# A change to a kernel

A Trainium2 kernel in raw Bass. Each change is traced through the code before it is run; then its result is given, and at the end why.

## The kernel

This version passes the check below. Parts that the changes do not touch are left out, as marked.

~~~python
from contextlib import ExitStack
import concourse.bass as bass
from concourse import mybir
P = 128
B = 8
N = 512
T = N // P
HEADS = 8
GROUPS = 2
DH = 64
HPG = HEADS // GROUPS
INTER = 1408
IT = INTER // P
RANK = 8
EPS = 1e-5
EPS_RMS = 1e-8
# ... lines 17 to 22 stand in the diff
def tile_of(t, i):
    if isinstance(i, int):
        return t[:, i, :]
    return t[:, bass.ds(i, 1), :].rearrange("p a n -> p (a n)")
def rows_of(dram, b):
    if isinstance(b, int):
        return dram[b, :, :].rearrange("(t p) n -> p t n", p=P)
    return dram[bass.ds(b, 1), :, :].rearrange("a (t p) n -> p (a t) n", p=P)
def blocks_of(row):
# ... lines 32 to 34 left out
        last = nc.tensor.matmul(out, lhsT, rhs, start=(n == 0), stop=(n == len(pairs) - 1))
# ... lines 36 to 59 left out
def row_scales(nc, s, pool, mv, ve, rs, shift, exponent, step, at):
    nc.gpsimd.tensor_scalar(ve, mv[:, :, 1], EPS, None, ALU.add)
    nc.gpsimd.tensor_scalar(shift, mv[:, :, 0], -1.0, None, ALU.mult).then_inc(step, 1)
    pool.wait_ge(step, at + 1)
    nc.gpsimd.tensor_tensor(rs, ve, exponent, ALU.pow).then_inc(step, 1)
    pool.wait_ge(step, at + 2)
    return nc.gpsimd.tensor_tensor(shift, shift, rs, ALU.mult)
class FirstNorm:
    def __init__(self, nc, s, stack, name):
        def sb(what, shape):
            return stack.enter_context(nc.sbuf_tensor(f"{name}_{what}", shape, F32, side="right"))
        def sem(what):
            return s.stack.enter_context(nc.semaphore(f"{name}_{what}"))
        self.bn, self.mv = sb("bn", [P, T, 6]), sb("mv", [P, T, 2])
        self.ve, self.rs, self.shift = sb("ve", [P, T]), sb("rs", [P, T]), sb("shift", [P, T])
# ... lines 75 to 84 left out
    def row_scales(self, nc, s, pool):
        pool.wait_ge(self.stats, 1)
        row_scales(nc, s, pool, self.mv, self.ve[:, :], self.rs[:, :], self.shift[:, :],
                   s.minus_half[:, :], self.pool_step, 0).then_inc(self.scales, 1)
def attention_and_map(nc, s, resident, x_in, xt_in, factors, bias, x_out, attention_buffers, following):
    if True:
        def sb(name, shape, dt=F32):
            return resident.enter_context(nc.sbuf_tensor(name, shape, dt))
        def sem(name):
            return s.stack.enter_context(nc.semaphore("a0_" + name))
# ... lines 95 to 108 left out
        rs = sb("rs", [P, T])
        shift = sb("shift", [P, T])
# ... lines 111 to 134 left out
        score = [s.banks.enter_context(nc.psum_tensor(f"score{i}", [P, N], F32)) for i in range(2)]
        turned = [s.banks.enter_context(nc.psum_tensor(f"turned{i}", [P, N], F32)) for i in range(2)]
        context = [s.banks.enter_context(nc.psum_tensor(f"context{i}", [P, N], F32)) for i in range(T)]
# ... lines 138 to 155 left out
        def map_sem(name):
            return s.stack.enter_context(nc.semaphore("f0_" + name))
# ... lines 158 to 176 left out
        def _(sp):
# ... lines 178 to 188 left out
                    if b > 0:
                        sp.wait_ge(x_loaded, b * 16)
                    else:
                        sp.wait_ge(first_x_loaded[T - 1], 16)
                    load_x(b + 1)
                for h in range(2):
                    load_half(b, h)
                if b == 0:
                    sp.dma_start(s.factor_sum[:, :, :], rows_of(factors, 0)).then_inc(factor_loaded, 16)
# ... lines 198 to 206 stand in the diff
            def store_last():
                sp.wait_ge(m_added, B * T)
                sp.dma_start(rows_of(x_out, B - 1), s.x[:, (B - 1) * T:, :]).then_inc(stored[B - 1], 16)
            rest.store_last = store_last
        @block.gpsimd
        def _(pool):
            def scales_of(b):
                pool.wait_ge(stats, b + 1)
                nc.gpsimd.tensor_scalar(raw_eps[:, b % T, :], mv[:, :, 1], EPS, EPS, ALU.add, ALU.mult)
                row_scales(nc, s, pool, mv, ve[:, :], rs[:, :], shift[:, :], s.minus_half[:, :],
                           pool_step, b * 2).then_inc(scales, 1)
            def scaled_x(b, tiles):
                if tiles[0] == 0:
                    pool.wait_ge(scales, b + 1)
                for t in tiles:
                    if b > 0:
                        pool.wait_ge(xl_ready, (b - 1) * T + t + 1)
                    nc.gpsimd.tensor_scalar(x_scaled[:, t, :], s.x[:, b * T + t, :], rs[:, t:t + 1], 1.0,
# ... lines 225 to 319 left out
        def _(act):
            def hi_of_xn(b, p, t):
# ... lines 322 to 325 left out
                nc.scalar.activation(xh[p][:, t, :], s.x[:, b * T + t, :], ACT.Identity, bias=shift[:, t:t + 1],
                                     scale=rs[:, t:t + 1]).then_inc(xh_ready, 1)
# ... lines 328 to 467 left out
        def _(dve):
# ... lines 469 to 484 left out
            def lo_of_xn(b, p, t):
                dve.wait_ge(scaled_ready, b * T + t + 1)
                dve.wait_ge(xh_ready, b * T + t + 1)
                nc.vector.scalar_tensor_tensor(out=xl[p][:, t, :], in0=x_scaled[:, t, :], scalar=shift[:, t:t + 1],
# ... lines 489 to 494 left out
            def maximum(b, p, t):
# ... lines 496 to 498 left out
                nc.vector.reduce_max(neg_max[:, p * T + t:p * T + t + 1], score[t % 2][:, :], AX,
# ... lines 500 to 667 left out
            def attention_tile_stats(t):
                if t == 0:
                    dve.wait_ge(s.x_first_loaded, 16)
                tile = nc.vector.bn_stats(following.bn[:, t, :], s.x_pair[:, 0, t, :])
# ... lines 672 to 677 left out
            def map_body(b, p):
                for t in range(T):
                    map_lo(b, p, t)
                    if t < 2 and b < B - 1:
                        map_tile_stats(b + 1, 2 * t)
                        map_tile_stats(b + 1, 2 * t + 1)
                        if t == 1:
                            map_stats(b + 1)
                    if b == 7 and t < 2:
# ... lines 687 to 692 stand in the diff
                if b in (4, 5):
                    query_weights_lo(2 * (b - 4))
                    query_weights_lo(2 * (b - 4) + 1)
                if b in (4, 5):
                    attention_tile_stats(2 * (b - 4))
                    attention_tile_stats(2 * (b - 4) + 1)
                if b == 6:
                    key_value_weights_lo(0)
                    key_value_weights_lo(1)
# ... lines 702 to 705 left out
        def _(pe):
            def scores(b, p, t, first):
# ... lines 708 to 717 left out
                for k in range(T):
                    if first and t == 0:
                        pe.wait_ge(xl_ready, k + 1)
                    for l, r in ((xh, xh), (xl, xh), (xh, xl)):
                        own = nc.tensor.matmul(score[t % 2][:, t * P:], l[p][:, k, block_at(t)], r[p][:, k, t * P:],
                                               start=(k == 0 and l is xh and r is xh),
                                               stop=(k == T - 1 and r is xl))
                own.then_inc(scored, 1)
# ... lines 726 to 798 left out
def prepare(nc, s):
    s.identity = s.stack.enter_context(nc.sbuf_tensor("identity", [P, P], F32))
    s.minus_half = s.stack.enter_context(nc.sbuf_tensor("minus_half", [P, T], F32))
    s.minus_one = s.stack.enter_context(nc.sbuf_tensor("minus_one", [P, T], F32))
    s.eps_rms = s.stack.enter_context(nc.sbuf_tensor("eps_rms", [P, T], F32))
    s.waits_passed = s.stack.enter_context(nc.semaphore("waits_passed"))
    zeroed = s.stack.enter_context(nc.semaphore("identity_zeroed"))
# ... lines 806 to 819 left out
SUM_LAG = OUT_LAG + 2
NAMES = ["v", "q1", "q2", "q3", "h0", "h1", "wo0", "wo1", "h2", "h3", "wo2", "k", "wo3", "q0", "vt"]
SPLIT = [name for name in NAMES if name[0] != "w"]
OWN = ("v", "q1", "q2", "q3")
FIRST_STATS, FIRST_SCALES = (0, 1, 2, 2), (3, 4)
STATS = (16, 18, 21, 22)
SCALES = (31, 0)
H = (5, 6, 8, 11)
# ... lines 828 to 833 stand in the diff
    waiting = [(name, 1 if name[0] == "h" or name == "v" else 3 * T) for name in NAMES]
    at = room = 0
    for u in range(UNITS):
        shares.append([])
        room = min(room, 0) + (SHARE_BESIDE_OUT if (u - OUT_LAG) % T < 2 else SHARE if u < 6 * T else SHARE_AT_END)
        while waiting and room >= 0.5:
            name, count = waiting[0]
            cost = 2 if name[0] == "h" or name == "v" else 1
            i = NAMES.index(name)
            earliest = [end[n] + (2 if n[0] == "w" else 3) for n in NAMES[max(i - 2, 0):max(i - 1, 0)] if n in end]
            earliest += {"wo0": [CONVERT[-1] - UNITS + 2], "k": [end.get("h3", 0) + 3],
                         "h0": [H[0] + 2], "h1": [H[1] + 2], "h2": [H[2] + 2], "h3": [H[3] + 2]}.get(name, [])
# ... lines 846 to 855 left out
    assert not waiting
# ... lines 857 to 864 left out
assert max(END[name] + LAG.get(name, 2) for name in SPLIT) < UNITS
def side_at(b, name):
    return side_use(b, name) % 2
def side_use(b, name):
    if isinstance(b, int) and b <= 0:
        return AHEAD + b * len(SPLIT) + SPLIT.index(name)
    j = NAMES.index(name)
    if isinstance(b, int) and b >= B - 1 and name[0] == "w":
        missing = [n for n in NAMES[:j] if n in SPLIT and (b == B or n not in OWN)]
        j -= len(missing) + (AHEAD if b == B else 0)
    return b * len(NAMES) + (AHEAD - T + j)
def side_split(b, name):
    return b * len(SPLIT) + (AHEAD + SPLIT.index(name) + 1)
def side_works(u, first, last, drain):
    return [w for w in SHARES[u] if side_runs(w[0], first, last, drain)]
def side_done(u, first, last, drain, lag):
    return [name for name in NAMES if END[name] + min(lag, LAG.get(name, lag)) == u
            and side_runs(name, first, last, drain)]
def side_runs(name, first, last, drain):
# ... lines 884 to 889 stand in the diff
    s.prob = sb("prob", [P, T, N])
    s.total = sb("total", [P, T, N])
# ... lines 892 to 897 stand in the diff
        if when == "start":
            for dst, src in ((s.prob[:, :, :], wq_t), (s.total[:, :, :], wo_t),
                             (blocks_of(s.out_sum[:, 0, :]), wk_t), (blocks_of(s.out_sum[:, 1, :]), wv_t)):
                sp.dma_start(dst, src.rearrange("(k p) n -> p k n", p=P)).then_inc(s.w_loaded, 16)
            for dst, src in ((s.feature[:, 0, :], norm_scale), (s.feature[:, 1, :], split_scale)):
                sp.dma_start(dst, src).then_inc(s.w_loaded, 16)
        else:
            sp.dma_start(s.x_pair[:, 0, :, :], rows_of(x_in, 0)).then_inc(s.x_first_loaded, 16)
    return fetch
def attention_tensors(nc, s, stack):
    def sb(name, shape, dt=F32):
        return stack.enter_context(nc.sbuf_tensor("g_" + name, shape, dt))
# ... lines 910 to 917 left out
    g.h, g.xn = sb("h", [P, 2, N]), sb("xn", [P, 2, N])
    g.kh, g.kl = sb("kh", [P, 2, GROUPS, N], F32R), sb("kl", [P, 2, GROUPS, N], F32R)
    g.v = sb("v", [P, 2, T, GROUPS, 2 * DH], F32R)
    g.q = sb("q", [P, HEADS, N], F32R)
    g.pth, g.ptl = sb("pth", [P, 2, T, N], F32R), sb("ptl", [P, 2, T, N], F32R)
    g.woh, g.wol = sb("woh", [P, T, N], F32R), sb("wol", [P, T, N], F32R)
    g.v_lo_part = sb("v_lo_part", [DH, 2, N])
    g.v_turned = sb("v_turned", [P, N])
# ... lines 926 to 935 stand in the diff
    g.features_ready, g.wq_hi, g.wq_lo = sem("features_ready"), sem("wq_hi"), sem("wq_lo")
    g.wkv_hi, g.wkv_lo = sem("wkv_hi"), sem("wkv_lo")
    g.wo_hi, g.wo_lo = sem("wo_hi"), sem("wo_lo")
    return g
def grouped_attention(nc, s, x_in, x_out, fetch, norm_in, following):
    if True:
        def sem(name):
            return s.stack.enter_context(nc.semaphore("a1_" + name))
        own, rest = s.g, s.first_map
        wqh, wql, wkh, wkl, wvh, wvl = own.wqh, own.wql, own.wkh, own.wkl, own.wvh, own.wvl
        woh, wol, hth, htl, res, h, q = own.woh, own.wol, own.hth, own.htl, own.res, own.h, own.q
        kh, kl, v, pth, ptl, oh, ol = own.kh, own.kl, own.v, own.pth, own.ptl, own.oh, own.ol
# ... lines 948 to 953 stand in the diff
        neg_max, row_sum, inv_sum = own.neg_max, own.row_sum, own.inv_sum
        score, turned, output, side = s.score, s.turned, s.output, s.side
        x_loaded = [s.x_first_loaded, sem("x_loaded1")]
        res_loaded, stored = sem("res_loaded"), sem("stored")
        s.attended_stored = stored
        own_bn, stats, pool_step, scales = norm_in.own_bn, norm_in.stats, sem("pool_step"), sem("scales")
        h_ready, kept_ready, exponents_set = sem("h_ready"), sem("kept_ready"), sem("exponents_set")
        side_ready, side_hi, side_free = sem("side_ready"), sem("side_hi"), sem("side_free")
# ... lines 962 to 974 left out
        def _(sp):
            def store(b):
                if isinstance(b, int) and b == B - 1:
                    sp.wait_ge(last_added, T)
                else:
                    sp.wait_ge(added, (b + 2) * T)
                sp.dma_start(rows_of(x_out, b), res[:, :, :]).then_inc(stored, 16)
            def body(b, p, first, last):
                def load_x(b, p):
# ... lines 984 to 989 stand in the diff
                    sp.wait_ge(x_loaded[p], (b - p) * 8 + 16)
                    load_x(b + 2, p)
                if first:
                    repeat_k(-1, 1)
                    rest.store_last()
                if not first:
                    sp.wait_ge(stored, b * 16)
                    if b == 1:
                        sp.wait_ge(s.mixed_stored[5], 16)
                    sp.dma_start(res[:, :, :], rows_of(x_in, b - 1)).then_inc(res_loaded, 16)
# ... lines 1000 to 1007 stand in the diff
                sp.wait_ge(side_free, side_use(b, "k") + 1)
                for part in (kh, kl):
                    for g in range(GROUPS):
                        sp.dma_start(part[HALF[1 - g], 1 - p, g, :].bitcast(F32),
                                     part[HALF[g], 1 - p, g, :].bitcast(F32)).then_inc(k_repeated, 16)
            sp.sem_inc(stored, 16)
            written_out(body)
            sp.wait_ge(stored, B * 16)
# ... lines 1016 to 1018 left out
        def _(pool):
            pool.sem_inc(added, T)
            pool.sem_inc(ol_ready, T)
            def scales_of(b, p, part):
                at = b * 6
                if part == 0:
# ... lines 1025 to 1032 left out
                    nc.gpsimd.tensor_scalar(shift[:, :], mv[:, :, 0], -1.0, None, ALU.mult).then_inc(pool_step, 1)
# ... lines 1034 to 1037 left out
                    nc.gpsimd.tensor_tensor(shift[:, :], shift[:, :], power[:, 0, :], ALU.mult)
                elif part == 1:
                    nc.gpsimd.tensor_tensor(rms[:, :], power[:, 1, :], power[:, 0, :], ALU.mult).then_inc(pool_step, 1)
                    pool.wait_ge(pool_step, at + 3)
                    nc.gpsimd.tensor_tensor(rms[:, :], rms[:, :], s.eps_rms[:, :], ALU.add).then_inc(pool_step, 1)
                    pool.wait_ge(pool_step, at + 4)
                    nc.gpsimd.tensor_tensor(inv_rms[:, :], rms[:, :], s.minus_one[:, :],
                                            ALU.pow).then_inc(pool_step, 1)
                    pool.wait_ge(pool_step, at + 5)
                    nc.gpsimd.tensor_tensor(hs[:, :], power[:, 0, :], inv_rms[:, :], ALU.mult).then_inc(pool_step, 1)
                    nc.gpsimd.tensor_tensor(hshift[:, :], shift[:, :], inv_rms[:, :],
                                            ALU.mult).then_inc(scales, 1)
            def keep_scales(b, p):
# ... lines 1051 to 1054 left out
                nc.gpsimd.tensor_copy(kept[:, p, 1, :], shift[:, :]).then_inc(kept_ready, 1)
# ... lines 1056 to 1091 left out
            def output_weights_lo(k):
                pool.wait_ge(own.wo_hi, k + 1)
                nc.gpsimd.tensor_tensor(wol[:, k, :], total[:, k, :], woh[:, k, :].bitcast(F32),
                                        ALU.subtract).then_inc(own.wo_lo, 1)
            def step(b, p, u, first, last, drain):
                if u > 0 or not first:
                    if not drain or u == 0:
                        normalise(b * UNITS + u - 1, u + 3)
                if first and u - 1 in LAST_MAP:
                    rest.add(B - 1, LAST_MAP.index(u - 1))
                if first and u - 1 in OUTPUT_WEIGHTS:
                    output_weights_lo(OUTPUT_WEIGHTS.index(u - 1))
                for m, at in enumerate(CONVERT):
                    if at + 1 == u and not drain:
# ... lines 1106 to 1108 left out
                if u in RESIDUAL and not first:
                    residual(b - 1, 1 - p, RESIDUAL.index(u))
# ... lines 1111 to 1113 left out
                if u in ADD and not first and not drain:
                    add(b - 1, ADD.index(u))
                if not last and not drain:
                    if first and u in FIRST_SCALES:
                        scales_of(1, 1, FIRST_SCALES.index(u))
# ... lines 1119 to 1125 left out
                for u in range(UNITS):
                    step(b, p, u, first, last, False)
            written_out(body)
            for u in range(WO[-1] + 3):
                if u == WO[1]:
                    following.row_scales(nc, s, pool)
                step(B, 0, u, False, True, True)
        @block.scalar
        def _(act):
# ... lines 1135 to 1140 stand in the diff
                act.wait_ge(side_ready, side_use(b, name) + 1)
                src = side[side_at(b, name)]
                if name[0] == "h":
                    t = int(name[1])
                    last = nc.scalar.copy(hth[:, :, t * P:(t + 1) * P], blocks_of(src[:, :]))
                elif name[0] == "q":
                    m = int(name[1])
                    for e, half in enumerate(HALF):
                        last = nc.scalar.copy(q[half, 2 * m + e, :], src[half, :])
# ... lines 1150 to 1168 left out
            def output_weights_hi(k):
                if k == 0:
                    act.wait_ge(rest.mix_ready, B * T)
                nc.scalar.copy(woh[:, k, :], total[:, k, :]).then_inc(own.wo_hi, 1)
# ... lines 1173 to 1188 left out
            hi_of(-1, 1, "h3")
# ... lines 1190 to 1196 left out
            def step(b, p, u, first, last, drain):
                g = b * UNITS + u
                turn_u = u - TURN_LAG
                if not (first and turn_u < 0) and not (drain and turn_u >= 0):
# ... lines 1201 to 1206 left out
                for name in side_done(u, first, last, drain, 1):
                    if name in SPLIT:
                        hi_of(b, p, name)
                if not drain:
                    exp(g, u, first)
                if first and u in LAST_MAP:
                    rest.norm(B - 1, LAST_MAP.index(u))
                if first and u in OUTPUT_WEIGHTS:
                    output_weights_hi(OUTPUT_WEIGHTS.index(u))
                done = u - OUT_LAG - 1
                if done % T == 0 and not (first and done < 0) and not (drain and done >= 0):
                    v_lo_of(b * HEADS + done // T, done // T)
                if u in NORM and not first:
                    norm(b - 1, NORM.index(u))
                if u in H and not last and not drain:
                    h_of(b + 1, 1 - p, H.index(u))
# ... lines 1223 to 1229 left out
        def _(dve):
# ... lines 1231 to 1244 left out
            def lo_of(b, p, name, part=None):
                dve.wait_ge(side_hi, side_split(b, name))
                if name == "vt":
                    dve.wait_ge(side_free, side_use(b, name))
# ... lines 1249 to 1270 left out
            def total_of(b, use, t):
                dve.wait_ge(side_ready, use + 1)
# ... lines 1273 to 1287 left out
                if hd % 2 == 0 and not (is_first(b) and hd >= 0):
                    dve.wait_ge(ol_ready, b * T + m + 1)
                nc.vector.tensor_tensor(out_sum[HALF[hd % 2], m % T, :], output[hd % 2][HALF[0], :],
                                        v_lo_part[:, hd % 2, :], ALU.add).then_inc(sum_ready, 1)
            def hi_of_output(b, m):
                dve.wait_ge(sum_ready, b * HEADS + 2 * m + 2)
                if b == 0 and m == 0:
                    dve.wait_ge(s.mixed_stored[6], 16)
                nc.vector.tensor_copy(oh[:, m, :], out_sum[:, m, :]).then_inc(oh_ready, 1)
# ... lines 1297 to 1302 stand in the diff
            lo_of(-1, 1, "h1")
            mixed_of(0)
            lo_of(-1, 1, "h2")
            lo_of(-1, 1, "h3")
            mixed_of(1)
            mixed_of(2)
            lo_of(-1, 1, "k")
            lo_of(-1, 1, "q0")
            lo_of(-1, 1, "vt")
            mixed_of(3)
            rest.output_stats(B - 1)
            def step(b, p, u, first, last, drain):
                g = b * UNITS + u
                if not drain:
                    dve.wait_ge(scored, g + 1)
                    at = u % 4
                    nc.vector.reduce_max(neg_max[:, at:at + 1], score[u % 2][:, :], AX,
                                         negate=True).then_inc(max_ready, 1)
                if (u > 0 or not first) and (not drain or u == 0):
# ... lines 1322 to 1324 left out
                for name in side_done(u, first, last, drain, 2):
                    if name in SPLIT:
                        lo_of(b, p, name, 0 if name == "q0" else None)
                if u == END["q0"] + 3 and side_runs("q0", first, last, drain):
                    lo_of(b, p, "q0", 1)
                turn_u = u - TURN_LAG
                if not (first and turn_u < 0) and not (drain and turn_u >= 0):
# ... lines 1332 to 1336 left out
                for name in side_done(u, first, last, drain, 1):
                    if name not in SPLIT:
                        total_of(b - 1, side_use(b, name), int(name[2]))
                done = u - SUM_LAG
                if done % T == 0 and not (first and done < 0) and not (drain and done >= 0):
                    hd = done // T
                    sum_of(b, hd)
                for m, at in enumerate(CONVERT):
                    if at == u and not drain:
# ... lines 1346 to 1351 stand in the diff
                    if u == STATS[t] and b < B - 2:
                        stats_of(b + 2, p, t)
            def body(b, p, first, last):
                for u in range(UNITS):
                    step(b, p, u, first, last, False)
            written_out(body)
            for u in range(WO[-1] + 2):
                if u == WO[0]:
# ... lines 1360 to 1366 left out
        def _(pe):
# ... lines 1368 to 1370 left out
            def turn_h(b, use, t):
# ... lines 1372 to 1376 left out
                last.then_inc(side_ready, 1)
            def turn_v(b, use):
# ... lines 1379 to 1383 left out
                last.then_inc(side_ready, 1)
            def split(lh, ll, rh, rl):
                return ((lh, rh), (ll, rh), (lh, rl))
            def side_share(b, name, start, end, done):
                use, out = side_use(b, name), side[side_at(b, name)]
# ... lines 1389 to 1394 left out
                if name == "k" and start == 0:
                    pe.wait_ge(side_free, side_use(b, "h3") + 1)
                if name == "wo0" and start == 0:
                    pe.wait_ge(ol_ready, (b + 1) * T)
                    if b == 1:
                        pe.wait_ge(own.wo_lo, T)
                for m in range(start, end):
                    k, n = m // 3, m % 3
                    if name in ("k", "vt"):
                        wh, wl = (wkh, wkl) if name == "k" else (wvh, wvl)
                        pairs = split(wh[:, k, :], wl[:, k, :], hth[:, k, :], htl[:, k, :])
# ... lines 1406 to 1412 left out
                if done:
                    last.then_inc(side_ready, 1)
# ... lines 1415 to 1424 left out
            pe.wait_ge(own.wkv_lo, T)
            side_share(-1, "k", 0, 3 * T, True)
            pe.wait_ge(own.wq_lo, T)
# ... lines 1428 to 1431 left out
            def step(b, p, u, first, last, drain):
                g = b * UNITS + u
                turn_u = u - TURN_LAG
                if not (first and turn_u < 0) and not (drain and turn_u >= 0):
# ... lines 1436 to 1445 left out
                if not drain:
                    hd, row = u // T, u % T
                    if u == 0:
                        pe.wait_ge(side_free, side_use(b - 1, "q0") + 1)
                        pe.wait_ge(k_repeated, (b + 1) * 64)
                    elif u % (2 * T) == 0:
                        pe.wait_ge(side_free, side_use(b, f"q{u // (2 * T)}") + 1)
# ... lines 1453 to 1458 left out
                if out_u % T < 2 and not (first and out_u < 0) and not (drain and out_u >= 0):
# ... lines 1460 to 1472 left out
                for name, start, end, done in side_works(u, first, last, drain):
# ... lines 1474 to 1480 left out
INNER_PAIRS = IT + T // 2
# ... lines 1482 to 1485 left out
def ffn_fetch(nc, s, gate_t, up_t, down_t, x_in):
    s.ffn_x_loaded = s.stack.enter_context(nc.semaphore("f1_x_first_loaded"))
    s.ffn_raw_loaded = s.stack.enter_context(nc.semaphore("f1_raw_first_loaded"))
    def fetch(sp):
        sp.dma_start(s.x_pair[:, 0, :, :], rows_of(x_in, 0)).then_inc(s.ffn_x_loaded, 16)
        for j, src in enumerate((gate_t, up_t, down_t)):
            sp.dma_start(s.x_pair[:, 1, j, :], src[0, :, :]).then_inc(s.ffn_raw_loaded, 16)
    return fetch
def gated_ffn(nc, s, gate_t, up_t, down_t, gate_s, up_s, down_s, x_in, out, norm_in):
    with ExitStack() as ctx:
        def sb(name, shape, dt=F32):
            return ctx.enter_context(nc.sbuf_tensor("f_" + name, shape, dt))
        def sem(name):
            return s.stack.enter_context(nc.semaphore("f1_" + name))
        def bank(name):
            return ctx.enter_context(nc.psum_tensor("f_" + name, [P, N], F32))
        wh, wl = sb("wh", [P, IT, 3, N], F32R), sb("wl", [P, IT, 3, N], F32R)
        inner_scale = sb("inner_scale", [P, 2, IT])
        down_scale = sb("down_scale", [P, N])
        x = s.x_pair
        xn = sb("xn", [P, T, N])
        xth, xtl = sb("xth", [P, T, N], F32R), sb("xtl", [P, T, N], F32R)
        silu = sb("silu", [P, 2, N])
# ... lines 1509 to 1516 stand in the diff
        inner = [bank(f"inner{i}") for i in range(4)]
        down = [bank(f"down{i}") for i in range(T)]
        raw = [x[:, 1, 0:3, :], y[:, 0:3, :]]
        raw_loaded = [s.ffn_raw_loaded, sem("raw_loaded1")]
        scale_loaded, wh_ready, wl_ready = sem("scale_loaded"), sem("wh_ready"), sem("wl_ready")
        x_loaded, stored = [s.ffn_x_loaded, sem("x_loaded1")], sem("stored")
        own_bn, stats, pool_step, scales = norm_in.own_bn, norm_in.stats, norm_in.pool_step, norm_in.scales
        xn_ready, turn_ready, th_ready, tl_ready = sem("xn_ready"), sem("turn_ready"), sem("th_ready"), sem("tl_ready")
        gate_ready, up_ready, silu_ready, hidden_ready = (
            sem("gate_ready"), sem("up_ready"), sem("silu_ready"), sem("hidden_ready"))
        hh_ready, hl_ready, down_used = sem("hh_ready"), sem("hl_ready"), sem("down_used")
        y_ready, own_obn, ostats, opool, oscales = (
# ... lines 1529 to 1535 stand in the diff
        @block.sync
        def _(sp):
            sp.wait_ge(s.attended_stored, (B + 1) * 16)
            for dst, src in ((inner_scale[:, 0, :], gate_s), (inner_scale[:, 1, :], up_s),
                             (down_scale[:, :], down_s.partition_broadcast(P))):
                sp.dma_start(dst, src).then_inc(scale_loaded, 16)
            for i in range(1, IT):
                if i >= 2:
                    sp.wait_ge(wl_ready, i - 1)
                for j, src in enumerate((gate_t, up_t, down_t)):
# ... lines 1546 to 1553 stand in the diff
            def body(b, p, first, last):
                if not first:
                    store(b - 1, 1 - p)
                if not last and not first:
                    sp.wait_ge(stored, b * 16)
                    sp.dma_start(x[:, 1 - p, :, :], rows_of(x_in, b + 1)).then_inc(x_loaded[1 - p], 16)
            over_batches(sp, body)
            for t in range(T):
                sp.wait_ge(last_added, t + 1)
# ... lines 1563 to 1565 left out
        def _(pool):
            def scales_of(b):
# ... lines 1568 to 1570 left out
                row_scales(nc, s, pool, mv, ve[:, :], rs[:, :], shift[:, :], s.minus_half[:, :],
                           pool_step, b * 2).then_inc(scales, 1)
            def lo_of_hidden(b, i, at):
                pool.wait_ge(hh_ready, b * IT + i + 1)
# ... lines 1575 to 1584 left out
            def body(b, p, first, last):
                for i in range(IT):
# ... lines 1587 to 1599 left out
        def _(act):
            def normalised(b, p):
# ... lines 1602 to 1604 left out
                for t in range(T):
                    nc.scalar.activation(xn[:, t, :], x[:, p, t, :], ACT.Identity, bias=shift[:, t:t + 1],
                                         scale=rs[:, t:t + 1]).then_inc(xn_ready, 1)
            def hi_of_xt(b, t, bank_of):
                if t == 0 and not is_first(b):
                    act.wait_ge(up_ready, b * IT)
# ... lines 1611 to 1613 left out
            def silu_of(b, p, i, first):
                act.wait_ge(gate_ready, b * IT + i + 1)
                if not (first and i < 2):
                    act.wait_ge(hidden_ready, b * IT + i - 1)
# ... lines 1618 to 1629 left out
            def body(b, p, first, last):
                for i in range(IT):
                    if first:
                        act.wait_ge(raw_loaded[i % 2], (i // 2 + 1) * 48)
                        nc.scalar.copy(wh[:, i, :, :], raw[i % 2]).then_inc(wh_ready, 1)
# ... lines 1635 to 1645 left out
        def _(dve):
# ... lines 1647 to 1664 left out
            def hidden_of(b, p, i, first):
                dve.wait_ge(up_ready, b * IT + i + 1)
                dve.wait_ge(silu_ready, b * IT + i + 1)
                if not (first and i < 2):
                    dve.wait_ge(hl_ready, b * IT + i - 1)
# ... lines 1670 to 1673 left out
                if not (first and i < 2):
                    dve.wait_ge(down_used, b * IT + i - 1)
                dve.wait_ge(hidden_ready, b * IT + i + 1)
                nc.vector.tensor_copy(hh[:, at, :], hidden[:, at, :]).then_inc(hh_ready, 1)
            def y_of(b, t):
                dve.wait_ge(down_used, (b + 1) * IT)
# ... lines 1680 to 1687 left out
                for t in range(T):
                    last = nc.vector.bn_aggr(omv[:, t, :], obn[:, t, :])
                last.then_inc(ostats, 1)
            for t in range(T):
                lo_of_xt(0, t, turn_bank(0, t))
            dve.wait_ge(scale_loaded, 48)
            def body(b, p, first, last):
                for i in range(IT):
                    if first:
# ... lines 1697 to 1710 stand in the diff
                    hidden_of(b, p, i, first)
                    if i == 0 and not first:
                        output_stats(b - 1)
                    if i == (IT - 1 if first else 8) and not last:
                        stats_of(b + 1, 1 - p)
# ... lines 1716 to 1727 stand in the diff
            output_stats(B - 1)
            for t in range(T):
                dve.wait_ge(normed, (B - 1) * T + t + 1)
                last_x = x[:, (B - 1) % 2, t, :]
                nc.vector.tensor_tensor(last_x, last_x, y[:, t, :], ALU.add).then_inc(last_added, 1)
        @block.tensor
        def _(pe):
            def turn(b, p, t):
                pe.wait_ge(xn_ready, b * T + t + 1)
                if not is_first(b):
                    pe.wait_ge(hidden_ready, b * IT - 1 + t // 2)
                for k in range(T):
                    cols = slice(k * P, (k + 1) * P)
                    last = nc.tensor.transpose(inner[turn_bank(p, t)][:, cols], xn[:, t, cols], s.identity[:, :])
# ... lines 1742 to 1748 stand in the diff
                    pe.wait_ge(hidden_ready, b * IT + i - 1)
                for j, done in ((0, gate_ready), (1, up_ready)):
                    pairs = []
                    for k in range(T):
                        cols = slice(k * P, (k + 1) * P)
                        pairs += [(wh[:, i, j, cols], xth[:, k, :]), (wh[:, i, j, cols], xtl[:, k, :])]
                        if with_lo:
                            pairs.append((wl[:, i, j, cols], xth[:, k, :]))
                    products(nc, inner[pair_at(p, i) + j][:, :], pairs).then_inc(done, 1)
            def down_of(b, p, i, first, with_lo):
                pe.wait_ge(hl_ready, b * IT + i + 1)
# ... lines 1760 to 1762 left out
                for t in range(T):
                    cols = slice(t * P, (t + 1) * P)
                    halves = ((hh, wh), (hl, wh), (hh, wl)) if with_lo else ((hh, wh), (hl, wh))
                    for n, (l, r) in enumerate(halves):
                        last = nc.tensor.matmul(down[t][:, :], l[:, at, cols], r[:, i, 2, :],
                                                start=(i == 0 and n == 0),
                                                stop=(i == IT - 1 and n == len(halves) - 1))
                last.then_inc(down_used, 1)
            for t in range(T):
                turn(0, 0, t)
            def batch(b, p, first, last, with_lo):
                for i in range(IT):
                    inner_of(b, p, i, first, with_lo)
                    if i > 0:
                        down_of(b, p, i - 1, first, with_lo)
                if not last:
# ... lines 1779 to 1796 stand in the diff
    x_attended = nc.dram_tensor("x_attended", [B, N, N], F32).ap()
    with ExitStack() as stack:
        s = Shared()
        s.stack = stack
        prepare(nc, s)
        attention_norm = FirstNorm(nc, s, stack, "a1_norm")
        ffn_norm = FirstNorm(nc, s, stack, "f1_norm")
# ... lines 1804 to 1809 stand in the diff
                return fetch
            attention_and_map(nc, s, ExitStack(), x_in, xt_in, factors, bias, x_mixed, attention_buffers,
                              attention_norm)
            ffn_start = ffn_fetch(nc, s, gate_t, up_t, down_t, x_attended)
            grouped_attention(nc, s, x_mixed, x_attended, ffn_start, attention_norm, ffn_norm)
        gated_ffn(nc, s, gate_t, up_t, down_t, gate_s, up_s, down_s, x_attended, out, ffn_norm)
def kernel(L0_attn_x, L0_ffn_factors, L0_ffn_bias, L1_attn_norm_scale, L1_attn_split_scale,
           L1_attn_Wq, L1_attn_Wk, L1_attn_Wv, L1_attn_Wo,
# ... lines 1818 to 1823 left out
    def inner_tiles(w):
        return w.reshape(IT, P, T, P).transpose(0, 3, 2, 1).reshape(IT, P, N)
    arrays = {
# ... lines 1827 to 1829 left out
        "gate_t": inner_tiles(L1_ffn_gate_w), "up_t": inner_tiles(L1_ffn_up_w),
        "down_t": L1_ffn_down_w.T.reshape(IT, P, N),
# ... lines 1832 to 1840 left out
~~~

## The check

Each version is built for the chip and then run in the instruction-level simulator with its race detector on. The run must end, and the outputs must be finite and agree with the reference within bounds. A version can fail by a data race, a semaphore race, a deadlock, NaN or inf, wrong values, a read of memory that it has not written, or a refusal by the build. The simulator fills memory that was never written with NaN and refuses most reads of bytes that still belong to an earlier tile.

## Change 1, to the kernel above

~~~diff
--- before.py
+++ after.py
@@ -17,6 +17,7 @@
 F32 = mybir.dt.float32
 F32R = mybir.dt.float32r
 I32 = mybir.dt.int32
+U16 = mybir.dt.uint16
 ALU = mybir.AluOpType
 ACT = mybir.ActivationFunctionType
 AX = mybir.AxisListType.X
@@ -198,9 +199,15 @@
             sp.dma_start(bias_rows[:, :], bias.partition_broadcast(P)).then_inc(bias_loaded, 16)
             sp.wait_ge(ctx_ready, B * T)
             fetch(sp, "start")
+            for n in range(T):
+                fetch_piece(s, sp, n)
             for b in range(B - 1):
                 sp.wait_ge(m_added, (b + 1) * T)
                 sp.dma_start(rows_of(x_out, b), s.x[:, b * T:(b + 1) * T, :]).then_inc(stored[b], 16)
+                if b == 3:
+                    sp.wait_ge(s.piece_read, T)
+                    for n in range(T, BY_MAP):
+                        fetch_piece(s, sp, n)
                 if b == 1:
                     sp.wait_ge(stored[0], 16)
                     fetch(sp, "stored")
@@ -687,6 +694,8 @@
                         key_value_weights_lo(2 + t)
                     mixed_of(b - 1, t)
                     map_tile_output_stats(b - 1, t)
+                    if t < MAP_PIECES[b]:
+                        read_piece(nc, s, dve, sum(MAP_PIECES[:b]) + t)
                 map_output_stats(b - 1)
                 if b == 3:
                     attention_features()
@@ -828,6 +837,11 @@
 CONVERT = (25, 26, 32, 39)
 SHARE, SHARE_AT_END, SHARE_BESIDE_OUT = 8, 7, 3
 LAST_MAP = (0, 1, 2, 3)
+PIECES = 3 * IT
+MAP_PIECES = (0, 0, 2, 2, 0, 0, 2, 2)
+STEP_PIECES = [(20, 28, 30)] * (B - 1) + [(5, 8, 14, 20)]
+assert sum(MAP_PIECES) + sum(len(steps) for steps in STEP_PIECES) == PIECES
+LOW_COLUMN, LOW_COUNT = 24, 28
 OUTPUT_WEIGHTS = (14, 16, 18, 20)
 def side_schedule():
     shares, end = [], {}
@@ -884,6 +898,23 @@
     if name[0] == "w":
         return not first
     return not drain and (not last or name in OWN)
+BY_MAP = sum(MAP_PIECES)
+def first_piece(b):
+    return BY_MAP + sum(len(steps) for steps in STEP_PIECES[:b])
+def piece_place(s, n):
+    if n < BY_MAP:
+        return s.x_pair[:, 1, n % T, :]
+    return s.g.h[:, (n - BY_MAP) % 2, :]
+def piece_slot(n):
+    return n % T if n < BY_MAP else T + (n - BY_MAP) % 2
+def piece_count(n):
+    return (n // T + 1) * 16 if n < BY_MAP else ((n - BY_MAP) // 2 + 1) * 16
+def fetch_piece(s, sp, n):
+    sp.dma_start(piece_place(s, n), s.gated_weights[n % 3][n // 3, :, :]).then_inc(s.piece_loaded[piece_slot(n)], 16)
+def read_piece(nc, s, dve, n):
+    dve.wait_ge(s.piece_loaded[piece_slot(n)], piece_count(n))
+    low_halves = piece_place(s, n).bitcast(U16).rearrange("p (n two) -> p n two", two=2)[:, :, 0]
+    nc.vector.reduce_max(s.g.bits[:, n:n + 1], low_halves, AX).then_inc(s.piece_read, 1)
 def attention_fetch(nc, s, stack, norm_scale, split_scale, wq_t, wk_t, wv_t, wo_t, x_in):
     def sb(name, shape):
         return stack.enter_context(nc.sbuf_tensor("g_" + name, shape, F32, side="right"))
@@ -892,6 +923,9 @@
     s.out_sum = sb("out_sum", [P, T, N])
     s.feature = sb("feature", [P, 4, T])
     s.raw_k, s.raw_v = blocks_of(s.out_sum[:, 0, :]), blocks_of(s.out_sum[:, 1, :])
+    s.piece_loaded = [s.stack.enter_context(nc.semaphore(f"f1_piece_loaded{i}")) for i in range(T + 2)]
+    s.piece_read, s.lo_step, s.lo_turned = [
+        s.stack.enter_context(nc.semaphore("f1_" + name)) for name in ("piece_read", "lo_step", "lo_turned")]
     s.w_loaded = s.stack.enter_context(nc.semaphore("a1_w_loaded"))
     s.x_first_loaded = s.stack.enter_context(nc.semaphore("a1_x_first_loaded"))
     def fetch(sp, when):
@@ -926,10 +960,11 @@
     g.var, g.power, g.exponents = sb("var", [P, 2, T]), sb("power", [P, 2, T]), sb("exponents", [P, 2, T])
     g.shift = sb("shift", [P, T])
     g.kept = sb("kept", [P, 2, 2, T])
-    g.rms, g.inv_rms = sb("rms", [P, T]), sb("inv_rms", [P, T])
+    g.rms, g.inv_rms = s.rms, sb("inv_rms", [P, T])
     g.hs, g.hshift = sb("hs", [P, T]), sb("hshift", [P, T])
     g.obn, g.omv = sb("obn", [P, T, 6]), sb("omv", [P, T, 2])
     g.ove, g.ors, g.oshift = sb("ove", [P, T]), sb("ors", [P, T]), sb("oshift", [P, T])
+    g.bits = sb("bits", [P, PIECES])
     g.neg_max, g.row_sum, g.inv_sum = sb("neg_max", [P, 4]), sb("row_sum", [P, 4]), sb("inv_sum", [P, 4])
     def sem(name):
         return s.stack.enter_context(nc.semaphore("a1_" + name))
@@ -948,6 +983,7 @@
         v_lo_part, xn, v_turned = own.v_lo_part, own.xn, own.v_turned
         x, prob, total, out_sum, feature = s.x_pair, s.prob, s.total, s.out_sum, s.feature
         bn, mv = norm_in.bn, norm_in.mv
+        lo_row = h[0:1, 0, 0:P]
         var, power, exponents = own.var, own.power, own.exponents
         shift, kept, rms, inv_rms, hs, hshift = own.shift, own.kept, own.rms, own.inv_rms, own.hs, own.hshift
         obn, omv, ove, ors, oshift = own.obn, own.omv, own.ove, own.ors, own.oshift
@@ -984,6 +1020,7 @@
                     sp.wait_ge(s.mixed_stored[b], 16)
                     sp.dma_start(x[:, p, :, :], rows_of(x_in, b)).then_inc(x_loaded[p], 16)
                 if first:
+                    sp.wait_ge(s.piece_read, BY_MAP)
                     load_x(1, 1)
                 if b < B - 2:
                     sp.wait_ge(h_ready, (b + 1) * T)
@@ -1000,8 +1037,23 @@
                     if last:
                         sp.wait_ge(h_ready, B * T)
                         fetch(sp)
-                if not last:
+                n = first_piece(b)
+                if last:
+                    sp.wait_ge(s.piece_read, n)
+                    fetch_piece(s, sp, n)
+                    fetch_piece(s, sp, n + 1)
+                    for at in (n, n + 1):
+                        sp.wait_ge(s.piece_read, at + 1)
+                        fetch_piece(s, sp, at + 2)
+                    sp.wait_ge(s.lo_step, 1)
+                    sp.dma_start(lo_row, s.lo_column).then_inc(s.lo_turned, 16)
+                else:
+                    sp.wait_ge(side_ready, side_use(b, "h3") + 1)
+                    fetch_piece(s, sp, n)
+                    fetch_piece(s, sp, n + 1)
                     repeat_k(b, p)
+                    sp.wait_ge(s.piece_read, n + 1)
+                    fetch_piece(s, sp, n + 2)
                 if not first:
                     store(b - 1)
             def repeat_k(b, p):
@@ -1135,6 +1187,8 @@
             def h_of(b, p, t):
                 if t == 0:
                     act.wait_ge(scales, b + 1)
+                    if b > 1:
+                        act.wait_ge(s.piece_read, first_piece(b - 1))
                 nc.scalar.activation(h[:, t % 2, :], x[:, p, t, :], ACT.Identity, bias=hshift[:, t:t + 1],
                                      scale=hs[:, t:t + 1]).then_inc(h_ready, 1)
             def hi_of(b, p, name):
@@ -1297,6 +1351,14 @@
             def mixed_of(t):
                 rest.mixed_of(B - 1, t)
                 rest.tile_output_stats(B - 1, t)
+            def low_column():
+                dve.wait_ge(s.piece_read, PIECES)
+                nc.vector.reduce_max(s.lo_column, own.bits[:, :], AX).then_inc(s.lo_step, 1)
+            def low_count():
+                dve.wait_ge(s.lo_turned, 16)
+                nc.vector.reduce_max(s.lo_most, lo_row, AX).then_inc(s.lo_step, 1)
+                dve.wait_ge(s.lo_step, 2)
+                nc.vector.tensor_scalar(s.lo_counts, s.lo_most, 0.0, None, ALU.is_gt).then_inc(s.lo_step, 1)
             dve.sem_inc(total_ready, 2)
             dve.wait_ge(s.mixed_stored[4], 16)
             lo_of(-1, 1, "h0")
@@ -1346,6 +1408,12 @@
                         hi_of_output(b, m)
                     if at - UNITS == u and not first:
                         hi_of_output(b - 1, m)
+                if not drain and u in STEP_PIECES[b]:
+                    read_piece(nc, s, dve, first_piece(b) + STEP_PIECES[b].index(u))
+                if last and not drain and u == LOW_COLUMN:
+                    low_column()
+                if last and not drain and u == LOW_COUNT:
+                    low_count()
                 for t in range(T):
                     if first and u == FIRST_STATS[t]:
                         stats_of(1, 1, t)
@@ -1509,8 +1577,6 @@
         hidden = sb("hidden", [P, 2, N])
         hh, hl = sb("hh", [P, 2, N], F32R), sb("hl", [P, 2, N], F32R)
         y = sb("y", [P, T, N])
-        lo_max, lo_column, lo_row = sb("lo_max", [P, IT]), sb("lo_column", [P, 1]), sb("lo_row", [1, P])
-        lo_most, lo_counts = sb("lo_most", [1, 1]), sb("lo_counts", [1, 1], I32)
         bn, mv, ve, rs, shift = norm_in.bn, norm_in.mv, norm_in.ve, norm_in.rs, norm_in.shift
         obn, omv = sb("obn", [P, T, 6]), sb("omv", [P, T, 2])
         ove, ors, oshift = sb("ove", [P, T]), sb("ors", [P, T]), sb("oshift", [P, T])
@@ -1529,7 +1595,6 @@
             sem("y_ready"), sem("own_obn"), sem("ostats"), sem("opool"), sem("oscales"))
         normed, added = sem("normed"), sem("added")
         last_added = sem("last_added")
-        lo_step, lo_turned = sem("lo_step"), sem("lo_turned")
         block = ctx.enter_context(nc.Block())
         def is_first(b):
             return isinstance(b, int) and b == 0
@@ -1546,8 +1611,6 @@
                     sp.dma_start(raw[i % 2][:, j, :], src[i, :, :]).then_inc(raw_loaded[i % 2], 16)
             sp.wait_ge(wl_ready, IT)
             sp.dma_start(x[:, 1, :, :], rows_of(x_in, 1)).then_inc(x_loaded[1], 16)
-            sp.wait_ge(lo_step, 2)
-            sp.dma_start(lo_row[:, :], lo_column[:, :]).then_inc(lo_turned, 16)
             def store(b, p):
                 sp.wait_ge(added, (b + 2) * T)
                 sp.dma_start(rows_of(out, b), x[:, p, :, :]).then_inc(stored, 16)
@@ -1697,14 +1760,6 @@
                         dve.wait_ge(wh_ready, i + 1)
                         nc.vector.tensor_tensor(wl[:, i, :, :], raw[i % 2], wh[:, i, :, :].bitcast(F32),
                                                 ALU.subtract).then_inc(wl_ready, 1)
-                        dve.wait_ge(wl_ready, i + 1)
-                        largest = nc.vector.tensor_reduce(lo_max[:, i:i + 1], wl[:, i, :, :].bitcast(F32),
-                                                          mybir.AxisListType.XY, ALU.max,
-                                                          apply_absolute_value=True)
-                        if i == IT - 1:
-                            largest.then_inc(lo_step, 1)
-                            dve.wait_ge(lo_step, 1)
-                            nc.vector.reduce_max(lo_column[:, :], lo_max[:, :], AX).then_inc(lo_step, 1)
                     if i == 0 and not first:
                         for t in range(T):
                             y_of(b - 1, t)
@@ -1716,12 +1771,6 @@
                 if not last:
                     for t in range(T):
                         lo_of_xt(b + 1, t, turn_bank(1 - p, t))
-                if first:
-                    dve.wait_ge(lo_turned, 16)
-                    nc.vector.reduce_max(lo_most[:, :], lo_row[:, :], AX).then_inc(lo_step, 1)
-                    dve.wait_ge(lo_step, 3)
-                    nc.vector.tensor_scalar(lo_counts[:, :], lo_most[:, :], 0.0, None,
-                                            ALU.is_gt).then_inc(lo_step, 1)
             over_batches(dve, body)
             for t in range(T):
                 y_of(B - 1, t)
@@ -1742,7 +1791,7 @@
                 last.then_inc(turn_ready, 1)
             def inner_of(b, p, i, first, with_lo):
                 if first:
-                    pe.wait_ge(wl_ready, i + 1)
+                    pe.wait_ge(wl_ready if with_lo else wh_ready, i + 1)
                 if i == 0:
                     pe.wait_ge(tl_ready, (b + 1) * T)
                 if i >= 2:
@@ -1779,18 +1828,18 @@
                     for t in range(T):
                         turn(b + 1, 1 - p, t)
                 down_of(b, p, IT - 1, first, with_lo)
-            def batches_after_first(with_lo):
+            def batches(with_lo):
+                batch(0, 0, True, False, with_lo)
                 with pe.Fori(0, (B - 2) // 2) as i:
                     batch(i * 2 + 1, 1, False, False, with_lo)
                     batch(i * 2 + 2, 0, False, False, with_lo)
                 batch(B - 1, 1, False, True, with_lo)
-            batch(0, 0, True, False, True)
-            pe.wait_ge(lo_step, 4)
-            lo_count = pe.value_load(lo_counts[0:1, 0:1], min_val=0, max_val=1)
+            pe.wait_ge(s.lo_step, 3)
+            lo_count = pe.value_load(s.lo_counts, min_val=0, max_val=1)
             with pe.If(lo_count > 0):
-                batches_after_first(True)
+                batches(True)
             with pe.Else():
-                batches_after_first(False)
+                batches(False)
 def four_blocks(nc, x_in, xt_in, factors, bias, norm_scale, split_scale, wq_t, wk_t, wv_t, wo_t,
                 gate_t, up_t, down_t, gate_s, up_s, down_s, out):
     x_mixed = nc.dram_tensor("x_mixed", [B, N, N], F32).ap()
@@ -1804,6 +1853,10 @@
         with ExitStack() as tensors, ExitStack() as started, ExitStack() as banks, nc.Block() as s.block:
             s.banks = banks
             def attention_buffers():
+                s.gated_weights = (gate_t, up_t, down_t)
+                spare = attention_norm.shift
+                s.lo_column, s.lo_most, s.lo_counts = spare[:, 0:1], spare[0:1, 1:2], spare[0:1, 2:3].bitcast(I32)
+                s.rms = attention_norm.rs
                 s.x_pair = stack.enter_context(nc.sbuf_tensor("x_pair", [P, 2, T, N], F32, side="right"))
                 fetch = attention_fetch(nc, s, started, norm_scale, split_scale, wq_t, wk_t, wv_t, wo_t, x_mixed)
                 s.g = attention_tensors(nc, s, tensors)
~~~

### Trace

**Step 1, the hunks in order.**
- `U16` is added.
- Map sync queue: `fetch_piece` 0..3 after `fetch(sp, "start")`; 4..7 after the b == 3 store, behind `piece_read >= T`.
- Map DVE: `read_piece` inside the t loop.
- Constants: `PIECES` 33, `MAP_PIECES`, `STEP_PIECES`, `LOW_COLUMN`, `LOW_COUNT`.
- Helpers: places in `x_pair[:, 1]` and `g.h`, six `piece_loaded` semaphores.
- `attention_fetch`: creates the semaphores. `g.rms` becomes `s.rms`; `g.bits` [P, 33] is new; `lo_row` is `h[0:1, 0, 0:P]`.
- Grouped sync queue: waits and fetches of pieces 8..32, the `lo_row` DMA.
- ACT `h_of`: a `piece_read` wait. DVE: `low_column`, `low_count`, `read_piece` in steps.
- Gated block: the old lo buffers, semaphores, DMA and reductions go; PE waits `wh_ready` when not `with_lo`; batch 0 moves inside the branch.
- `attention_buffers`: `lo_column`, `lo_most`, `lo_counts` in `attention_norm.shift`; `s.rms` in `attention_norm.rs`.

**Step 2, counts.** `MAP_PIECES` sums to 8, so `BY_MAP` = 8. `STEP_PIECES` gives 7*3 + 4 = 25, total 33 = 3*IT. Map reads: b=2 takes 0,1; b=3 takes 2,3; b=6 takes 4,5; b=7 takes 6,7. `first_piece` gives 8, 11, ..., 26 for b=6 and 29 for b=7. `n // 3` reaches 10 and stays inside IT. Every column of `bits` is written before `low_column` reads it, behind `piece_read >= 33`.

**Step 3, map slots.** Pieces 0..3 take slots 0..3 with count 16, pieces 4..7 the same slots with count 32. Can a second fetch overtake a read? The wait `piece_read, T` precedes it, and pieces 0..3 are the first four reads. DVE reaches piece 3 in map b=3 without needing store 4, so this wait makes no cycle. The later owner, `load_x(1, 1)`, waits `piece_read, BY_MAP`. Each slot has its own semaphore with one DMA in flight, as the Trainium skill's DMA page asks of counts of 16.

**Step 4, does x_pair[:, 1] still hold live attention data at the first fetch?** `fetch(sp, "start")` follows `ctx_ready >= B * T` and already overwrites neighbouring buffers of the same reused area. Which old tensor lay under the second half of `x_pair` is left out, and so is what lay under `g.bits` at map b=2. No printed line shows a clash; both remain residual risks.

**Step 5, g.h against PE and ACT.** In body b the sync queue waits `side_ready, side_use(b, "h3") + 1`. PE turns h0..h3 for batch b+1 in order, so both h slots have been read. The fetches of n and n+1 follow. Body 0: 8 goes to slot 0, 9 to slot 1; then `piece_read >= 9` and 10 to slot 0 after 8 was read. Body 1: ACT calls `h_of(2, ...)` and waits `piece_read >= first_piece(1)` = 11, so 8, 9 and 10 are read before h is overwritten. Piece 11 (slot 1) is issued only after the h3 turn of that body, which descends from that ACT wait. Body 0 calls `h_of(1)` with no wait, and no piece lies in h yet. The middle and first trips are ordered.

**Step 6, last body.** n = 29: wait `piece_read >= 29`, fetch 29 (slot 1) and 30 (slot 0); wait 30, fetch 31; wait 31, fetch 32 (slot 0). Body 7 turns no h, since of the names in `SPLIT` `side_runs` keeps only `OWN`. `lo_row` overwrites slot 0 after `lo_step >= 1`, which follows all 33 reads. Counts for slot 0: piece 32 has (24 // 2 + 1)*16 = 208, and even indices 0..24 are 13 DMAs. For slot 1, piece 31 needs 192 from 12 DMAs. Both agree.

**Step 7, deadlock?** DVE at u=20 of body b waits for piece n, fetched after the h3 turn. h3 cannot start before H[3]+2 = 13, and the shares (8,8,3,3 per four units, about 68 cost ahead of it) with the `earliest` rule on wo1 end it near u=17. PE needs no DVE step beyond that. Piece n+1 is issued before `repeat_k`, so u=28 does not hang on k. Piece n+2 at u=30 needs `repeat_k`, hence k's low part two units after END["k"]. wo3, q0 and vt (36 units of work) follow k and vt must end by 30, which puts k near 23 and its low part near 25. The queue reaches the fetch.

In body 0 the queue first passes `repeat_k(-1, 1)` and `store_last`, which needs the adds around u=1..4. In body 7 it first needs `stored >= 112`, that is store 5, fed by adds in body 6. Piece 29 at u=5 therefore waits on nothing after itself. Store 6 is held until DVE u=24; only `res` for batch 7 and the drain come after it. No cycle is found.

**Step 8, final flag.** DVE gives `lo_step` 1 at u=24; SP moves the column; DVE waits `lo_turned >= 16`, gives 2, waits 2, gives 3. PE waits 3. The same-engine read of `lo_most` has its wait, which the Trainium skill's VectorE page requires. `lo_counts` holds int32 0 or 1 in `stack` storage that outlives the block. `attention_norm.shift` and `.rs` have no other printed user: `grouped_attention` takes only bn, mv, own_bn and stats, and `following.row_scales` in the drain acts on `ffn_norm`.

**Step 9, operand and meaning.** `bitcast(U16)` turns [P, 512] fp32 into [P, 1024]; the view keeps 512 elements at step 2, aligned to 2 bytes, all in SBUF with an fp32 output. Index 0 is the low half on a little-endian word. Values up to 65535 are exact in fp32. If every low half is zero, the weight fits bf16 and should have no low part in the F32R split. A nonzero low half only picks the fuller branch. Skipping `wl` is then harmless.

**Step 10, gated block.** With `with_lo` false, PE reads only `wh`, covered by `wh_ready >= i + 1`; reuse of raw buffers still waits on `wl_ready`, and so does the x load. `down_of` for i follows `inner_of` for i. With `with_lo` true the old wait stands. The removed wait on `lo_step, 2` left no remaining reader.

**Step 11, space.** Attention large tensors: wq 16, wk/wv 8, hth/htl 16, res 8, oh/ol 16, h/xn 8, kh/kl 16, v 8, q 16, pth/ptl 32, woh/wol 16, v_lo_part 4, v_turned 2 = 166 KiB; right side x_pair 16, prob, total, out_sum 24 = 40. That is 210944 B. Small: identity and constants 560, norms 352, feature 64, g small tensors about 580 with `bits` 132. The sum is about 212500 B against about 208 KiB, about 212800 B. Some shapes are inferred from use and the padding is not shown, so this is close but inside; `rms` returned 16 B.

**Step 12, weighing.** No fault is met on the printed lines. The riskiest new access is the DMA into `g.h`, closed by `act.wait_ge(s.piece_read, first_piece(b - 1))` and the `side_ready` wait. Space and hidden aliasing of `x_pair[:, 1]` and `bits` remain. The forecast is a pass.

Verdict before the run: it passes the check (chance of passing: 81 in 100).

### Result

The version passed the check. It also gave the right result on a Trainium2 chip.

## Why change 1 passed

A near version deadlocked:

~~~text
DeadlockException: Deadlock detected!
simulate(): machine quiescent with 39 timeline(s) still parked — deadlock:
  core 0 I-3936: parked on SemWait { wait: SyncWait { sync_type: semaphore, id: 199, ant_name: Some("a1_side_ready"), wait_mode: sem_ge_imm, wait_value: Some(15), wait_reg: None }, receive_overhead_ns: 0 }
  core 0 I-4197: parked on SemWait { wait: SyncWait { sync_type: semaphore, id: 205, ant_name: Some("a1_inv_ready"), wait_mode: sem_ge_imm, wait_value: Some(7), wait_reg: None }, receive_overhead_ns: 35 }
[cut]
~~~

From that version to this one:

~~~diff
--- before.py
+++ after.py
@@ -1188,6 +1188,6 @@
                 if t == 0:
                     act.wait_ge(scales, b + 1)
-                    if b > 0:
-                        act.wait_ge(s.piece_read, first_piece(b))
+                    if b > 1:
+                        act.wait_ge(s.piece_read, first_piece(b - 1))
                 nc.scalar.activation(h[:, t % 2, :], x[:, p, t, :], ACT.Identity, bias=hshift[:, t:t + 1],
                                      scale=hs[:, t:t + 1]).then_inc(h_ready, 1)
~~~

The most fragile place is the new ACT wait in `h_of`, because pieces and `h` share slots. `h_of(b + 1, 1 - p, ...)` runs in body b. The wait `if b > 1: act.wait_ge(s.piece_read, first_piece(b - 1))` therefore asks only for pieces of earlier bodies: nothing in body 0, 11 in body 1. Those reads never depend on the h being produced.

The near version asked for `first_piece(b)` with `b > 0`. In body 0, `h_of(1)` then waits for 11 reads, so for pieces 8, 9 and 10. The sync queue fetches piece 8 only after `sp.wait_ge(side_ready, side_use(b, "h3") + 1)`, and h3 is turned from the h that ACT has not written. ACT, PE, SP and DVE close a ring.

The message shows a wait for `a1_side_ready` at 15. With `AHEAD` = 7, inferred from the seven early side names, `side_use(0, "h3") + 1` is 7 + 7 + 1 = 15, so that parked wait is likely this one. The `a1_inv_ready` wait is likely downstream. The rule comes from the code and the message: a wait must not ask for an increment that follows output which the waiter issues only after that wait. The other direction is kept too: all earlier pieces are read before h is overwritten.

The trace in hindsight. Step 5 decided it: it ran `h_of(2)` against `first_piece(1)` = 11, noted that body 0 has no wait, and tied the next fetch to the h3 turn. Recounted, 8 + 3 = 11, and the slots and the counts 208 and 192 hold. Step 7 looked for the cycle mainly on the DVE and sync queues; its end times for h3 and k (`near 23`) are estimates that rest on left-out lines of `side_schedule`. Steps 4 and 11 rested on left-out allocations and padding; step 8 on printed users only. The result settles that the build had room and that the simulator met no aliasing fault in `x_pair[:, 1]` or `bits`. The right result on the chip is reported separately; it is no proof about other schedules.

To carry over. When a spare buffer slot is lent to a second stream, evaluate each new wait with the caller's real index in the first trip. Check that the count it asks for can be reached without the output that the waiter issues only after that wait.
